# A change to a kernel

A Trainium2 kernel in raw Bass. Each change is traced through the code before it is run; then its result is given, and at the end why.

## The inputs

From the reference program:

~~~python
kernel_name = 'mk_gnn_resnorm_d4_gnn_r64_02f18a'
~~~

The reference program's inputs, by name, type and shape:

~~~text
x: float32 [100000, 64]
src: int32 [50000]
dst: int32 [50000]
edge_attr_32: float32 [50000, 32]
edge_attr_64: float32 [50000, 64]
edge_type_10: int32 [50000]
L0_gnn_W1: float32 [64, 128]
L0_gnn_b1: float32 [128]
L0_gnn_W2: float32 [128, 64]
L0_gnn_b2: float32 [64]
L1_gnn_W_out: float32 [64, 64]
L1_gnn_b_out: float32 [64]
L1_gnn_attn_w: float32 [128]
L1_gnn_res_W: float32 [64, 64]
L1_gnn_res_b: float32 [64]
L2_gnn_relation_weight: float32 [10, 64, 64]
L2_gnn_res_fc_w: float32 [64, 64]
L2_gnn_res_fc2_w: float32 [64, 64]
L3_gnn_mW1: float32 [160, 128]
L3_gnn_mb1: float32 [128]
L3_gnn_mW2: float32 [128, 64]
L3_gnn_mb2: float32 [64]
L3_gnn_uW1: float32 [128, 128]
L3_gnn_ub1: float32 [128]
L3_gnn_uW2: float32 [128, 64]
L3_gnn_ub2: float32 [64]
~~~

## The kernel

This version passes the check below. Parts that the changes do not touch are left out, as marked.

~~~python
from contextlib import ExitStack
import concourse.bass as bass
from concourse import mybir
F32 = mybir.dt.float32
BF16 = mybir.dt.bfloat16
I32 = mybir.dt.int32
F16 = mybir.dt.float16
ALU = mybir.AluOpType
ACT = mybir.ActivationFunctionType
AX_X = mybir.AxisListType.X
P = 128
NODES = 100000
EDGES = 50000
D = 64
HID = 128
DE = 32
RELS = 10
PAIRS = RELS // 2
EPS = 1e-5
SLOPE = 0.01
BLOCKS = 98
# ... lines 22 to 25 left out
TILES = 4
EDGE_BLOCK = TILES * P
SLOTS = BLOCKS * EDGE_BLOCK
COLS = BLOCKS * TILES
# ... lines 30 to 35 left out
CHUNK = 14
# ... lines 37 to 41 left out
class Signal:
    def __init__(self, ctx, nc, name):
        self.sem = ctx.enter_context(nc.semaphore(name))
        self.base, self.step, self.turns = 0, 1, BLOCKS
    def __getitem__(self, n):
        return self.sem
    def part(self, n, k):
        return self.base + self.step * n + k
    def done(self, n):
        return self.part(n, self.step)
# ... lines 52 to 54 left out
    def __init__(self, signal, k):
        self.of, self.k = signal, k
    def __getitem__(self, n):
        return self.of.sem
    def done(self, n):
        return self.of.part(n, self.k)
class Landing:
    def __init__(self, ctx, nc, name, depth):
        self.sems = [ctx.enter_context(nc.semaphore(f"{name}_{k}")) for k in range(depth)]
        self.base, self.step, self.turns, self.depth = [0] * depth, 16, BLOCKS, depth
    def __getitem__(self, n):
        return self.sems[n % self.depth]
    def done(self, n):
        return self.base[n % self.depth] + self.step * (n // self.depth + 1)
# ... lines 69 to 71 left out
    def __init__(self, ctx, nc):
        self.ctx, self.nc, self.made, self.used = ctx, nc, {}, []
        self.phase = 0
    def get(self, name, step=1, turns=BLOCKS):
# ... lines 76 to 95 left out
    def __init__(self, sem):
        self.sem, self.count = sem, 0
# ... lines 98 to 100 left out
GROUP = 7
GROUPS = BLOCKS // GROUP
assert GROUPS * GROUP == BLOCKS
def over_turns(*stages):
    for turn in range(max(lag + blocks for _, lag, blocks in stages)):
        for stage, lag, blocks in stages:
            if 0 <= turn - lag < blocks:
                stage(turn - lag)
# ... lines 109 to 111 left out
def build(nc, ctx, ins, out):
    sig = Signals(ctx, nc)
    def sem(name):
        return ctx.enter_context(nc.semaphore(name))
    def sb(c, name, shape, dt=F32):
        return c.enter_context(nc.sbuf_tensor(f"{name}_{sig.phase}", shape, dt))
    def pb(c, name, shape):
        return c.enter_context(nc.psum_tensor(f"{name}_{sig.phase}", shape, F32))
# ... lines 120 to 139 left out
    ident = sb(ctx, "ident", [P, P])
# ... lines 141 to 149 left out
    w1_2 = sb(ctx, "w1_2", [P, HID])
    b1_col = sb(ctx, "b1_col", [HID, 1])
    w2 = sb(ctx, "w2", [HID, D])
    w2_cen = sb(ctx, "w2_cen", [HID, D])
# ... lines 154 to 167 left out
    u_w1_2 = sb(ctx, "u_w1_2", [P, HID])
    u_w1_low = sb(ctx, "u_w1_low", [P, HID])
    u_b1 = sb(ctx, "u_b1", [HID, 1])
    u_w2_cen = sb(ctx, "u_w2_cen", [HID, D])
    V_B1, V_B2, V_RES, V_OUT, V_UB2, V_MB2 = 0, 128, 192, 256, 320, 384
    split9 = sb(ctx, "split9", [9, 512], BF16)
# ... lines 174 to 183 left out
    inv_last = sb(early, "inv_last", [P, COLS])
# ... lines 185 to 193 left out
    with ExitStack() as c:
# ... lines 195 to 205 left out
        same = [sb(c, f"same{k}", [BLOCKS, EDGE_BLOCK]) for k in range(2)]
# ... lines 207 to 214 left out
        carry = sb(c, "carry", [BLOCKS, 2])
# ... lines 216 to 293 left out
        with nc.Block() as block:
# ... lines 295 to 690 left out
            def _(act):
# ... lines 692 to 696 left out
                for h in range(2):
                    nc.scalar.activation(node_root[:, h * HALF_COLS:(h + 1) * HALF_COLS], count_t[h][:, :], ACT.Sqrt,
                                         bias=ones[:, 0:1]).then_inc(scalar_steps, 1)
# ... lines 700 to 707 left out
        return table[b * EDGE_BLOCK:(b + 1) * EDGE_BLOCK, :].rearrange("(t p) d -> p t d", p=P)
    def cols_of(b):
        return slice(b * TILES, (b + 1) * TILES)
# ... lines 711 to 717 stand in the diff
            gcn, mlp = layer == "gcn", layer in ("gcn", "update")
            self.gcn, self.mlp = gcn, mlp
            tag = "n" if fed_by is None else "s"
            if fed_by is None:
                self.rows = sb(c, "n_rows", [P, AHEAD, ROWS, D])
            self.turned_s = sb(c, f"{tag}_turned_s", [P, 4, 512])
            self.square = sb(c, f"{tag}_square", [P, 2, ROWS, D])
            self.power = sb(c, f"{tag}_power", [P, 2, ROWS])
            self.deviation = sb(c, f"{tag}_deviation", [P, 2, ROWS])
# ... lines 727 to 735 stand in the diff
                self.hidden = sb(c, "n_hidden", [P, 2, 512])
            if gcn:
                self.conv = sb(c, "n_conv", [P, 4, ROWS, D])
                self.wide = sb(c, "n_wide", [P, AHEAD, ROWS, W0])
                self.convolved, self.conv_copied, self.numbered = sig.get("n_convolved"), sig.get("n_conv_copied"), sig.get("n_numbered")
                self.widened = sig.get("n_widened")
                self.conv_stored, self.tabled = sig.landing("n_conv_stored"), sig.landing("n_tabled", 1, AHEAD)
            if fed_by is None:
                self.loaded = sig.landing("n_loaded", 1, AHEAD)
# ... lines 745 to 756 stand in the diff
            if self.gcn:
                if n >= AHEAD:
# ... lines 759 to 767 left out
        def store(self, sp, n):
# ... lines 769 to 772 left out
            to = {"gcn": x1_table, "attention": x2_table, "relations": x3_table}[self.layer]
# ... lines 774 to 801 left out
        def project(self, pe, n):
            pe.wait_ge(self.copied[n], self.copied.done(n))
            if n >= 1:
                pe.wait_ge(self.bent[n - 1], self.bent.done(n - 1))
            if self.mlp:
                weights = w1_2 if self.gcn else u_w1_2
                for odd in range(2):
                    k = slice(odd * D, odd * D + D)
                    last = nc.tensor.matmul(self.hidden_t[:, odd, :], weights[k, :], self.turned_s[k, n % 4, :], start=True, stop=True)
                last.then_inc(self.projected[n], 1)
# ... lines 812 to 817 stand in the diff
                pe.wait_ge(self.ready[n - 2], self.ready.done(n - 2))
            for q in range(ROWS // 2):
                for odd in range(2):
                    last = nc.tensor.matmul(self.sums(n)[:, q // 2, 2 * (q % 2) + odd, :], self.hidden[:, n % 2, odd, q * P:(q + 1) * P],
                                            w2_cen[:, :], start=(q == 0 and odd == 0), stop=True, skip_group_check=True)
            last.then_inc(self.convolved[n], 1)
        def sum_up(self, pe, n):
            if self.gcn:
                pe.wait_ge(self.conv_copied[n], self.conv_copied.done(n))
            elif self.layer == "attention":
                pe.wait_ge(self.copied[n], self.copied.done(n))
# ... lines 829 to 837 stand in the diff
            if self.gcn:
                nc.tensor.matmul(to[:, :], ones3[:, :], b2_wide[:, :, :].rearrange("k j d -> k (j d)"), start=False, stop=False,
# ... lines 840 to 843 left out
            else:
                bias = {"attention": res_wide, "relations": None, "update": ub2_wide}[self.layer]
# ... lines 846 to 865 left out
        def copy(self, act, n):
            act.wait_ge(self.turned[n], self.turned.done(n))
            if n >= 4:
                act.wait_ge(self.summed[n - 4], self.summed.done(n - 4))
            nc.scalar.activation(self.turned_s[:, n % 4, :], self.turned_t[:, :], ACT.Copy).then_inc(self.copied[n], 1)
# ... lines 871 to 894 left out
        def roots(self, act, n):
            act.wait_ge(self.powered[n], self.powered.done(n))
            if n >= 2:
                act.wait_ge(self.inverted[n - 2], self.inverted.done(n - 2))
            nc.scalar.activation(self.deviation[:, n % 2], self.power[:, n % 2], ACT.Sqrt, bias=eps[:, 0:1]).then_inc(self.rooted[n], 1)
# ... lines 900 to 909 left out
        def powers(self, dve, n):
            dve.wait_ge(self.squared[n], self.squared.done(n))
            if n >= 2:
                dve.wait_ge(self.rooted[n - 2], self.rooted.done(n - 2))
            nc.vector.tensor_reduce(self.power[:, n % 2], self.square[:, n % 2], AX_X, ALU.add).then_inc(self.powered[n], 1)
        def invert(self, dve, n):
            dve.wait_ge(self.rooted[n], self.rooted.done(n))
            if n >= 2:
                dve.wait_ge(self.ready[n - 2], self.ready.done(n - 2))
            nc.vector.reciprocal(self.scale[:, n % 2], self.deviation[:, n % 2]).then_inc(self.inverted[n], 1)
# ... lines 920 to 957 left out
                    def load(n):
                        nodes.load(sp, n)
                    def store_table(n):
                        nodes.store_table(sp, n)
                    def store(n):
                        nodes.store(sp, n)
# ... lines 964 to 980 left out
                    def turn(n):
                        nodes.turn(pe, n)
                    def project(n):
                        nodes.project(pe, n)
                    def convolve(n):
                        nodes.convolve(pe, n)
                    def sum_up(n):
                        nodes.sum_up(pe, n)
# ... lines 989 to 996 left out
                    def copy(n):
                        nodes.copy(act, n)
                    def bend(n):
                        nodes.bend(act, n)
                    def squares(n):
                        nodes.squares(act, n)
                    def roots(n):
                        nodes.roots(act, n)
# ... lines 1005 to 1034 left out
                    def powers(n):
                        nodes.powers(dve, n)
                    def invert(n):
                        nodes.invert(dve, n)
                    def scale_rows(n):
                        nodes.scale_rows(dve, n)
# ... lines 1041 to 1051 left out
        def __init__(self, c, width=D, eased=False, masked=True, stored=True, sums=2):
# ... lines 1053 to 1070 left out
        def squares(self, act, n):
            act.wait_ge(self.summed[n], self.summed.done(n))
            if n >= 2:
                act.wait_ge(self.powered[n - 2], self.powered.done(n - 2))
            nc.scalar.activation(self.square[:, n % 2], self.sum_t[n % self.sums][:, :, 0:D], ACT.Square, scale=0.125).then_inc(self.squared[n], 1)
        def powers(self, dve, n):
            dve.wait_ge(self.squared[n], self.squared.done(n))
            if n >= 2:
                dve.wait_ge(self.rooted[n - 2], self.rooted.done(n - 2))
            nc.vector.tensor_reduce(self.power[:, n % 2], self.square[:, n % 2], AX_X, ALU.add).then_inc(self.powered[n], 1)
# ... lines 1081 to 1085 left out
        def roots(self, act, n, eased=False):
# ... lines 1087 to 1093 left out
        def invert(self, dve, n):
            dve.wait_ge(self.rooted[n], self.rooted.done(n))
            if n >= 2:
                dve.wait_ge(self.ready[n - 2], self.ready.done(n - 2))
            nc.vector.reciprocal(self.scale[:, n % 2], self.deviation[:, n % 2]).then_inc(self.inverted[n], 1)
# ... lines 1099 to 1103 left out
        def scale_rows(self, dve, n, masked=True, stored=None):
# ... lines 1105 to 1110 left out
        def store(self, sp, n, to):
            sp.wait_ge(self.ready[n], self.ready.done(n))
            sp.dma_start(to, self.res[:, n % 4]).then_inc(self.stored[n], 16)
        def wait_stored(self, sp):
            for n in range(BLOCKS - 4, BLOCKS):
                sp.wait_ge(self.stored[n], self.stored.done(n))
    def slots_of(g):
        return slice(g * GROUP * EDGE_BLOCK, (g + 1) * GROUP * EDGE_BLOCK)
    def place_of(b):
        return slice(b % GROUP * EDGE_BLOCK, (b % GROUP + 1) * EDGE_BLOCK)
    def by_groups(load):
        def at_turn(n):
# ... lines 1123 to 1125 left out
            elif n % GROUP == GROUP - 2 and n >= GROUP and n // GROUP + 1 < GROUPS:
                load(n // GROUP + 1)
        return at_turn
    def flags_of(table, b, parts):
# ... lines 1130 to 1136 stand in the diff
            same = sb(c, "a_same", [P, 2, GROUP * EDGE_BLOCK], BF16)
            root = sb(c, "a_root", [9, 2, GROUP * EDGE_BLOCK], BF16)
            scan = sb(c, "a_scan", [P, 2, EDGE_BLOCK])
            hidden = sb(c, "a_hidden", [P, 2, EDGE_BLOCK])
# ... lines 1141 to 1148 stand in the diff
            conv_out, terms_out = sig.landing("scaled_out"), sig.landing("rooted_out")
            scaled, index_kept, turned, scanned = sig.get("scaled"), sig.get("index_kept"), sig.get("turned"), sig.get("scanned")
            projected, bent, convolved = sig.get("projected"), sig.get("bent"), sig.get("convolved")
            conv_made, terms_made = sig.get("conv_made"), sig.get("terms_made")
            zeros_set = sem("a_zeros_set")
            with nc.Block() as block:
                @block.gpsimd
                def _(pool):
                    def gather(n):
                        if n >= 4:
                            pool.wait_ge(scaled[n - 4], scaled.done(n - 4))
# ... lines 1160 to 1167 stand in the diff
                            ).then_inc(gathered[n], 16)
                    over_turns((gather, 0, BLOCKS))
                @block.sync
                def _(sp):
                    sp.wait_ge(zeros_set, 1)
                    def load(n):
                        if n >= 4:
                            sp.wait_ge(turned[n - 4], turned.done(n - 4))
                        sp.dma_start(rows[:, n % 4, :, D:P], of_slots(own_scaled, n)).then_inc(own_in[n], 16)
                    def load_flags(g):
# ... lines 1178 to 1180 left out
                        if g >= 2:
                            sp.wait_ge(projected[0], projected.done(g * GROUP - GROUP - 1))
                        sp.dma_start(root[:, g % 2, :], root9[:, slots_of(g)]).then_inc(root_in[g], 16)
                    def load_rooted(n):
                        if n >= 4:
                            sp.wait_ge(terms_made[n - 4], terms_made.done(n - 4))
                        sp.dma_start(rooted[:, n % 4], of_slots(own_rooted, n)).then_inc(rooted_in[n], 16)
                    def store(n):
                        sp.wait_ge(conv_made[n], conv_made.done(n))
# ... lines 1190 to 1202 stand in the diff
                @block.tensor
                def _(pe):
                    def turn(n):
                        pe.wait_ge(own_in[n], own_in.done(n))
                        pe.wait_ge(scaled[n], scaled.done(n))
                        if n >= 2:
                            pe.wait_ge(scanned[n - 2], scanned.done(n - 2))
                        for t in range(TILES):
                            last = nc.tensor.transpose(rows_t[n % 2][:, t * P:(t + 1) * P], rows[:, n % 4, t, :], ident[:, :])
# ... lines 1212 to 1254 stand in the diff
                    dve.wait_ge(zeros_set, 1)
                    def scale(n):
# ... lines 1257 to 1259 left out
                        nc.vector.tensor_tensor(rows[:, n % 4, :, 0:D], got[:, n % 4, :, 0:D],
                                                got[:, n % 4, :, D + 2:D + 3].to_broadcast([P, TILES, D]), ALU.mult).then_inc(scaled[n], 1)
                        nc.vector.tensor_copy(slot_idx[:, :, cols_of(n)], got[:, n % 4, :, D:D + 2].rearrange("p t k -> p k t")
                                              ).then_inc(index_kept[n], 1)
                    def sum_up(n):
                        dve.wait_ge(turned[n], turned.done(n))
                        dve.wait_ge(flags_in[n // GROUP], flags_in.done(n // GROUP))
                        if n >= 2:
                            dve.wait_ge(projected[n - 2], projected.done(n - 2))
                        if n >= 1:
                            dve.wait_ge(scanned[n - 1], scanned.done(n - 1))
                        carry = scan[:, (n - 1) % 2, EDGE_BLOCK - 1:EDGE_BLOCK] if n else 0.0
                        nc.vector.tensor_tensor_scan(scan[:, n % 2, :], same[:, (n // GROUP) % 2, place_of(n)], rows_t[n % 2][:, :], carry,
                                                     ALU.mult, ALU.add).then_inc(scanned[n], 1)
                    def scale_conv(n):
# ... lines 1275 to 1281 stand in the diff
                        dve.wait_ge(rooted_in[n], rooted_in.done(n))
# ... lines 1283 to 1306 stand in the diff
            turned, scanned = sig.get("turned"), sig.get("scanned")
            def block_of(n):
                return BLOCKS - 1 - n
            with nc.Block() as block:
# ... lines 1311 to 1325 left out
                def _(sp):
# ... lines 1327 to 1338 left out
                    def store(n):
                        norm.store(sp, n, of_slots(x1_table, block_of(n)))
                    def load_nodes(n):
                        nodes.load(sp, n)
                    def store_nodes(n):
                        nodes.store(sp, n)
# ... lines 1345 to 1348 left out
                @block.tensor
                def _(pe):
# ... lines 1351 to 1360 stand in the diff
                        pe.wait_ge(root_in[n // GROUP], root_in.done(n // GROUP))
                        if n >= 2:
                            pe.wait_ge(norm.ready[n - 2], norm.ready.done(n - 2))
                        to = norm.sum_t[n % 2]
# ... lines 1365 to 1371 left out
                    def turn_nodes(n):
                        nodes.turn(pe, n)
                    def project_nodes(n):
                        nodes.project(pe, n)
                    def sum_nodes(n):
                        nodes.sum_up(pe, n)
# ... lines 1378 to 1380 left out
                def _(act):
                    def squares(n):
                        norm.squares(act, n)
                    def roots(n):
                        norm.roots(act, n, eased=True)
                    def copy_nodes(n):
                        nodes.copy(act, n)
                    def bend_nodes(n):
                        nodes.bend(act, n)
                    def squares_nodes(n):
                        nodes.squares(act, n)
                    def roots_nodes(n):
                        nodes.roots(act, n)
# ... lines 1394 to 1396 left out
                def _(dve):
                    def sum_up(n):
                        dve.wait_ge(turned[n], turned.done(n))
                        dve.wait_ge(flags_in[n // GROUP], flags_in.done(n // GROUP))
                        if n >= 2:
                            dve.wait_ge(norm.summed[n - 2], norm.summed.done(n - 2))
# ... lines 1403 to 1409 stand in the diff
                    def ease(n):
                        norm.ease(dve, n, eps_deg[:, cols_of(block_of(n))])
                    def invert(n):
                        norm.invert(dve, n)
                    def mask(n):
                        norm.mask(dve, n, is_first[:, cols_of(block_of(n))])
                    def scale(n):
                        norm.scale_rows(dve, n)
                    def powers_nodes(n):
                        nodes.powers(dve, n)
                    def invert_nodes(n):
                        nodes.invert(dve, n)
                    def scale_nodes(n):
                        nodes.scale_rows(dve, n)
# ... lines 1424 to 1426 left out
    class Softmax:
# ... lines 1428 to 1648 left out
        def turn_shares(self, pe, c, free, freed):
# ... lines 1650 to 1652 left out
            for t in range(TILES):
                to = self.share_t[c % 2][:, t, :] if self.share_t else self.small_t[:, 128 + t * self.chunk:128 + (t + 1) * self.chunk]
                last = nc.tensor.transpose(to, self.share[:, t * P:(t + 1) * P], ident[0:self.chunk, 0:self.chunk])
            last.then_inc(self.shares_turned[c], 1)
        def keep_shares(self, dve, c, free, freed):
# ... lines 1658 to 1660 left out
            nc.vector.tensor_copy(self.own_share[:, c % 2], self.small_t[:, 128:128 + TILES * self.chunk].rearrange(
                "p (t r) -> p t r", r=self.chunk)).then_inc(self.shares_kept[c], 1)
        def after(self, lag, stage, eng):
            def at_chunk_end(n):
                if n % self.chunk == self.chunk - 1:
                    stage(eng, n // self.chunk)
            return at_chunk_end, lag, BLOCKS
    def attention_phase():
# ... lines 1669 to 1675 stand in the diff
            source_score = sb(c, "t_source_score", [P, 2, TILES, CHUNK])
# ... lines 1677 to 1683 stand in the diff
            turned, scanned = sig.get("turned", 1, BLOCKS + X), sig.get("scanned", 1, BLOCKS + X)
            cleared = sem("t_cleared")
            with nc.Block() as block:
                @block.gpsimd
                def _(pool):
                    def gather(n):
                        if n >= RING:
                            pool.wait_ge(weighed[n - RING], weighed.done(n - RING))
# ... lines 1692 to 1702 left out
                def _(sp):
                    soft.load_first(sp)
                    sp.wait_ge(cleared, 2)
                    def load(n):
# ... lines 1707 to 1709 left out
                        if n >= 4:
                            sp.wait_ge(scanned[n - 4], scanned.done(n - 4))
                        sp.dma_start(keep[D:P, n % 4, :], flags_of(flags_f[0], n, D)).then_inc(same_in[n], 16)
                    def load_betas(b):
                        sp.wait_ge(soft.beta_out[b // CHUNK], soft.beta_out.done(b // CHUNK))
                        sp.wait_ge(scanned[b + X - 4], scanned.done(b + X - 4))
                        sp.dma_start(keep[0:D, (b + X) % 4, :], flags_of(betas[0], b, D)).then_inc(beta_in[b], 16)
                    def load_soft(n):
                        if n % CHUNK == 0:
# ... lines 1719 to 1727 stand in the diff
                        if n < BLOCKS:
                            pe.wait_ge(own_in[n], own_in.done(n))
# ... lines 1730 to 1739 stand in the diff
                        if n % CHUNK == 0:
                            if n // CHUNK - 1 >= 0:
                                pe.wait_ge(soft.kept[n // CHUNK - 1], soft.kept.done(n // CHUNK - 1))
                        nc.tensor.matmul(soft.score_t[:, :], soft.slide(score_cols, n), scan[:, n % SCANS, :],
# ... lines 1744 to 1751 left out
                    def add_up(b):
                        n = b + X
                        pe.wait_ge(scanned[n], scanned.done(n))
                        if b >= 2:
                            pe.wait_ge(norm.ready[b - 2], norm.ready.done(b - 2))
                        to = norm.sum_t[b % 2]
                        nc.tensor.matmul(to[:, :, :], ones3[:, :], out_wide[:, :, :], start=True, stop=False, skip_group_check=True)
                        for t in range(TILES):
                            k = slice(t * P, (t + 1) * P)
                            nc.tensor.matmul(to[:, t, :], scan[:, n % SCANS, k], w_out_cen[:, :], start=False, stop=False,
                                             skip_group_check=True)
                            last = nc.tensor.matmul(to[:, t, :], scan[:, b % SCANS, k], res_pair[:, 1, :], start=False, stop=True,
# ... lines 1764 to 1771 stand in the diff
                @block.scalar
                def _(act):
                    def keep_chunk(eng, k):
                        soft.keep(eng, k, ACT.Gelu, score_bias[0:CHUNK, 0:1])
                    def squares(n):
# ... lines 1777 to 1783 stand in the diff
                    nc.vector.memset(rows[:, :, :, :], 0.0).then_inc(cleared, 1)
                    nc.vector.memset(scan[0:D, :, :], 0.0).then_inc(cleared, 1)
# ... lines 1786 to 1797 stand in the diff
                        lower, upper = n >= X, n < BLOCKS
                        if lower:
# ... lines 1800 to 1803 left out
                        if n >= SCANS:
                            dve.wait_ge(norm.summed[n - SCANS], norm.summed.done(n - SCANS))
                        if n >= 1:
# ... lines 1807 to 1813 stand in the diff
                    def match_source(n):
                        dve.wait_ge(gathered[n], gathered.done(n))
                        if n >= 2:
                            dve.wait_ge(score_kept[n - 2], score_kept.done(n - 2))
                        nc.vector.tensor_tensor(matched[:, n % 2], got[:, n % RING],
                                                source_row[:, :].unsqueeze(1).to_broadcast([P, TILES, D]), ALU.mult).then_inc(source_matched[n], 1)
                    def keep_score(n):
                        dve.wait_ge(source_matched[n], source_matched.done(n))
                        if n // CHUNK - 2 >= 0:
                            dve.wait_ge(soft.scored[n // CHUNK - 2], soft.scored.done(n // CHUNK - 2))
                        nc.vector.tensor_reduce(source_score[:, (n // CHUNK) % 2, :, n % CHUNK], matched[:, n % 2], AX_X,
                                                ALU.add).then_inc(score_kept[n], 1)
                    def invert(n):
                        norm.invert(dve, n)
                    def mask(n):
# ... lines 1829 to 1841 stand in the diff
        X = CH + 8
        RING, SCANS = X + 4, X + 6
        with ExitStack() as c:
# ... lines 1845 to 1848 left out
            keep = sb(c, "r_keep", [P, 3, EDGE_BLOCK])
            scan = sb(c, "r_scan", [P, SCANS, EDGE_BLOCK])
# ... lines 1851 to 1855 left out
            bent = sb(c, "r_bent", [P, 2, EDGE_BLOCK])
# ... lines 1857 to 1876 left out
            def block_of(n):
                return BLOCKS - 1 - n
# ... lines 1879 to 1935 left out
                    def store(n):
                        norm.store(sp, n, of_slots(x3_table, block_of(n)))
# ... lines 1938 to 2003 left out
                    def turn_shares(eng, k):
                        soft.turn_shares(eng, k, soft.total_entered, k)
# ... lines 2006 to 2037 left out
                    def squares(m):
                        norm.squares(act, m)
                    def roots(m):
                        norm.roots(act, m)
# ... lines 2042 to 2112 left out
                    def powers(m):
                        norm.powers(dve, m)
                    def invert(m):
                        norm.invert(dve, m)
# ... lines 2117 to 2120 left out
                    def keep_shares(eng, k):
                        soft.keep_shares(eng, k, weighed, (k - 1) * CH - 1)
# ... lines 2123 to 2255 left out
                    def bend(n):
                        act.wait_ge(projected[n], projected.done(n))
                        nc.scalar.activation(hidden_t[n % 2][:, :], hidden_t[n % 2][:, :], ACT.Relu, bias=m_b1[:, 0:1]).then_inc(bent[n], 1)
# ... lines 2259 to 2263 left out
                    def squares(n):
                        norm.squares(act, n)
                    def roots(n):
                        norm.roots(act, n)
# ... lines 2268 to 2291 left out
                    def powers(n):
                        norm.powers(dve, n)
                    def invert(n):
                        norm.invert(dve, n)
# ... lines 2296 to 2326 left out
~~~

## The check

Each version is built for the chip and then run in the instruction-level simulator with its race detector on. The run must end, and the outputs must be finite and agree with the reference within bounds. A version can fail by a data race, a semaphore race, a deadlock, NaN or inf, wrong values, a read of memory that it has not written, or a refusal by the build. The simulator fills memory that was never written with NaN and refuses most reads of bytes that still belong to an earlier tile.

## Change 1, to the kernel above

~~~diff
--- before.py
+++ after.py
@@ -711,7 +711,7 @@
     def over_width(v, parts, rows, width):
         return v.unsqueeze(2).to_broadcast([parts, rows, width])
     class Nodes:
-        def __init__(self, c, layer, fed_by=None):
+        def __init__(self, c, layer, fed_by=None, slim=False):
             self.layer, self.fed_by, self.fed = layer, fed_by, None
             if fed_by is not None:
                 fed_by.fed = self
@@ -727,9 +727,10 @@
             self.scale = sb(c, f"{tag}_scale", [P, 2, ROWS])
             self.res = sb(c, f"{tag}_res", [P, 4, ROWS, D])
             self.turned_t = pb(c, f"{tag}_turned_t", [P, 512])
-            self.sum_t = [pb(c, f"{tag}_sum_t{h}", [P, 512]) for h in range(2)]
+            self.deep = 1 if slim else 2
+            self.sum_t = [pb(c, f"{tag}_sum_t{h}", [P, 512]) for h in range(self.deep)]
             if mlp:
-                self.hidden_t = pb(c, "n_hidden_t", [P, 2, 512])
+                self.hidden_t = pb(c, "n_hidden_t", [P, 512] if slim else [P, 2, 512])
                 self.hidden = sb(c, "n_hidden", [P, 2, 2, 512])
             if layer == "relations":
                 self.hidden_t = pb(c, "n_hidden_t", [P, 512])
@@ -745,12 +746,12 @@
             self.stored = sig.landing(f"{tag}_stored")
             self.turned, self.copied = (sig.get("n_turned"), sig.get("n_copied")) if fed_by is None else (sig.get("turned"), sig.get("copied"))
             if layer != "attention":
-                self.projected, self.bent = sig.get("n_projected"), sig.get("n_bent")
+                self.projected, self.bent = sig.get("n_projected", 1 + slim), sig.get("n_bent", 1 + slim)
             self.summed, self.squared = sig.get(f"{tag}_summed"), sig.get(f"{tag}_squared")
             self.powered, self.rooted = sig.get(f"{tag}_powered"), sig.get(f"{tag}_rooted")
             self.inverted, self.ready = sig.get(f"{tag}_inverted"), sig.get(f"{tag}_ready")
         def sums(self, n):
-            return self.sum_t[n % 2][:, :].rearrange("p (g j d) -> p g j d", g=2, d=D)
+            return self.sum_t[n % self.deep][:, :].rearrange("p (g j d) -> p g j d", g=2, d=D)
         def load(self, sp, n):
             if n >= AHEAD:
                 sp.wait_ge(self.turned[n - AHEAD], self.turned.done(n - AHEAD))
@@ -812,6 +813,23 @@
             else:
                 nc.tensor.matmul(self.hidden_t[:, :], fc1_pair[:, :], self.turned_s[:, n % 4, :], start=True,
                                  stop=True).then_inc(self.projected[n], 1)
+        def project_half(self, pe, odd, lag):
+            def at_turn(n):
+                pe.wait_ge(self.copied[n], self.copied.done(n))
+                if odd:
+                    pe.wait_ge(self.bent[n], self.bent.part(n, 1))
+                elif n >= 1:
+                    pe.wait_ge(self.bent[n - 1], self.bent.done(n - 1))
+                k = slice(odd * D, odd * D + D)
+                nc.tensor.matmul(self.hidden_t[:, :], u_w1_2[k, :], self.turned_s[k, n % 4, :], start=True, stop=True).then_inc(self.projected[n], 1)
+            return at_turn, lag, BLOCKS
+        def bend_half(self, act, odd, lag):
+            def at_turn(n):
+                act.wait_ge(self.projected[n], self.projected.part(n, odd + 1))
+                if n >= 2:
+                    act.wait_ge(self.summed[n - 2], self.summed.done(n - 2))
+                nc.scalar.activation(self.hidden[:, n % 2, odd, :], self.hidden_t[:, :], ACT.Relu, bias=u_b1[:, 0:1]).then_inc(self.bent[n], 1)
+            return at_turn, lag, BLOCKS
         def convolve(self, pe, n):
             pe.wait_ge(self.bent[n], self.bent.done(n))
             if n >= 2:
@@ -829,9 +847,9 @@
             else:
                 pe.wait_ge(self.bent[n], self.bent.done(n))
             if not self.gcn:
-                if n >= 2:
-                    pe.wait_ge(self.ready[n - 2], self.ready.done(n - 2))
-            to, rows_s = self.sum_t[n % 2], self.turned_s[:, n % 4]
+                if n >= self.deep:
+                    pe.wait_ge(self.ready[n - self.deep], self.ready.done(n - self.deep))
+            to, rows_s = self.sum_t[n % self.deep], self.turned_s[:, n % 4]
             hidden = self.hidden[:, n % 2] if self.layer in ("relations", "update") else None
             def pair(q):
                 return slice(q * P, (q + 1) * P)
@@ -1130,7 +1148,6 @@
         return table[b * EDGE_BLOCK:(b + 1) * EDGE_BLOCK].partition_broadcast(parts)
     def first_conv_phase():
         with ExitStack() as c:
-            nodes = Nodes(c, "relations")
             got = sb(c, "a_got", [P, 4, TILES, W0])
             rows = sb(c, "a_rows", [P, 4, TILES, P])
             rooted = sb(c, "a_rooted", [P, 4, TILES, D])
@@ -1141,8 +1158,8 @@
             conv = sb(c, "a_conv", [P, 4, TILES, D])
             terms = sb(c, "a_terms", [P, 4, TILES, D])
             rows_t = [pb(c, f"a_rows_t{h}", [P, EDGE_BLOCK]) for h in range(2)]
-            hidden_t = pb(c, "a_hidden_t", [P, EDGE_BLOCK])
-            conv_t = pb(c, "a_conv_t", [P, TILES, D])
+            hidden_t = [pb(c, f"a_hidden_t{h}", [P, EDGE_BLOCK]) for h in range(2)]
+            conv_t = [pb(c, f"a_conv_t{h}", [P, TILES, D]) for h in range(2)]
             gathered = sig.landing("gathered", TILES)
             own_in, rooted_in = sig.landing("own_in"), sig.landing("rooted_in")
             flags_in, root_in = sig.landing("flags_in", 1, 2, GROUPS), sig.landing("root_in", 1, 2, GROUPS)
@@ -1160,8 +1177,8 @@
                         if n >= 4:
                             pool.wait_ge(index_kept[n - 4], index_kept.done(n - 4))
                         for t in range(TILES):
-                            if t == TILES // 2 and n >= 5:
-                                pool.wait_ge(nodes.ready[n - 5], nodes.ready.done(n - 5))
+                            if t == TILES // 2 and n >= 4:
+                                pool.wait_ge(scanned[n - 4], scanned.done(n - 4))
                             nc.gpsimd.indirect_dma_start(
                                 out=got[:, n % 4, t, :], out_offset=None, in_=node_table,
                                 in_offset=bass.IndirectOffsetOnAxis(ap=src_idx[:, n * TILES + t:n * TILES + t + 1], axis=0)
@@ -1190,13 +1207,8 @@
                         sp.dma_start(of_slots(h_table, n), conv[:, n % 4]).then_inc(conv_out[n], 16)
                         sp.wait_ge(terms_made[n], terms_made.done(n))
                         sp.dma_start(of_slots(own_terms, n), terms[:, n % 4]).then_inc(terms_out[n], 16)
-                    def load_nodes(n):
-                        nodes.load(sp, n)
-                    def store_nodes(n):
-                        nodes.store(sp, n)
-                    over_turns((store_nodes, 7, BLOCKS), (store, 7, BLOCKS), (load, 0, BLOCKS), (load_nodes, 0, BLOCKS), (load_rooted, 3, BLOCKS),
+                    over_turns((store, 7, BLOCKS), (load, 0, BLOCKS), (load_rooted, 3, BLOCKS),
                                (by_groups(load_flags), 0, BLOCKS))
-                    nodes.wait_stored(sp)
                     for n in range(BLOCKS - 4, BLOCKS):
                         sp.wait_ge(conv_out[n], conv_out.done(n))
                         sp.wait_ge(terms_out[n], terms_out.done(n))
@@ -1212,43 +1224,27 @@
                         last.then_inc(turned[n], 1)
                     def project(n):
                         pe.wait_ge(root_in[n // GROUP], root_in.done(n // GROUP))
-                        if n >= 1:
-                            pe.wait_ge(bent[n - 1], bent.done(n - 1))
-                        nc.tensor.matmul(hidden_t[:, :], split9[:, V_B1:V_B1 + HID], root[:, (n // GROUP) % 2, place_of(n)], start=True, stop=False)
+                        if n >= 2:
+                            pe.wait_ge(bent[n - 2], bent.done(n - 2))
+                        nc.tensor.matmul(hidden_t[n % 2][:, :], split9[:, V_B1:V_B1 + HID], root[:, (n // GROUP) % 2, place_of(n)], start=True, stop=False)
                         pe.wait_ge(scanned[n], scanned.done(n))
-                        nc.tensor.matmul(hidden_t[:, :], w1_2[:, :], scan[:, n % 2, :], start=False, stop=True).then_inc(projected[n], 1)
+                        nc.tensor.matmul(hidden_t[n % 2][:, :], w1_2[:, :], scan[:, n % 2, :], start=False, stop=True).then_inc(projected[n], 1)
                     def convolve(n):
                         pe.wait_ge(bent[n], bent.done(n))
-                        if n >= 1:
-                            pe.wait_ge(conv_made[n - 1], conv_made.done(n - 1))
+                        if n >= 2:
+                            pe.wait_ge(conv_made[n - 2], conv_made.done(n - 2))
                         for t in range(TILES):
-                            last = nc.tensor.matmul(conv_t[:, t, :], hidden[:, n % 2, t * P:(t + 1) * P], w2_cen[:, 0:D], start=True, stop=True)
+                            last = nc.tensor.matmul(conv_t[n % 2][:, t, :], hidden[:, n % 2, t * P:(t + 1) * P], w2_cen[:, 0:D], start=True, stop=True)
                         last.then_inc(convolved[n], 1)
-                    def turn_nodes(n):
-                        nodes.turn(pe, n)
-                    def project_nodes(n):
-                        nodes.project(pe, n)
-                    def sum_nodes(n):
-                        nodes.sum_up(pe, n)
-                    over_turns((sum_nodes, 2, BLOCKS), (convolve, 3, BLOCKS), (project_nodes, 1, BLOCKS), (turn, 1, BLOCKS),
-                               (turn_nodes, 0, BLOCKS), (project, 2, BLOCKS))
+                    over_turns((convolve, 3, BLOCKS), (turn, 1, BLOCKS), (project, 2, BLOCKS))
                 @block.scalar
                 def _(act):
                     def bend(n):
                         act.wait_ge(projected[n], projected.done(n))
                         if n >= 2:
                             act.wait_ge(convolved[n - 2], convolved.done(n - 2))
-                        nc.scalar.activation(hidden[:, n % 2, :], hidden_t[:, :], ACT.Relu).then_inc(bent[n], 1)
-                    def copy_nodes(n):
-                        nodes.copy(act, n)
-                    def bend_nodes(n):
-                        nodes.bend(act, n)
-                    def squares_nodes(n):
-                        nodes.squares(act, n)
-                    def roots_nodes(n):
-                        nodes.roots(act, n)
-                    over_turns((bend, 3, BLOCKS), (squares_nodes, 2, BLOCKS), (roots_nodes, 2, BLOCKS), (bend_nodes, 1, BLOCKS),
-                               (copy_nodes, 0, BLOCKS))
+                        nc.scalar.activation(hidden[:, n % 2, :], hidden_t[n % 2][:, :], ACT.Relu).then_inc(bent[n], 1)
+                    over_turns((bend, 2, BLOCKS))
                 @block.vector
                 def _(dve):
                     nc.vector.memset(same[D:P, :, :], 0.0).then_inc(zeros_set, 1)
@@ -1275,7 +1271,7 @@
                         dve.wait_ge(convolved[n], convolved.done(n))
                         if n >= 4:
                             dve.wait_ge(conv_out[n - 4], conv_out.done(n - 4))
-                        nc.vector.tensor_tensor(conv[:, n % 4], conv_t[:, :, :], over_width(inv_last[:, cols_of(n)], P, TILES, D),
+                        nc.vector.tensor_tensor(conv[:, n % 4], conv_t[n % 2][:, :, :], over_width(inv_last[:, cols_of(n)], P, TILES, D),
                                                 ALU.mult).then_inc(conv_made[n], 1)
                     def add_terms(n):
                         dve.wait_ge(conv_made[n], conv_made.done(n))
@@ -1283,24 +1279,17 @@
                         if n >= 4:
                             dve.wait_ge(terms_out[n - 4], terms_out.done(n - 4))
                         nc.vector.tensor_tensor(terms[:, n % 4], conv[:, n % 4], rooted[:, n % 4], ALU.add).then_inc(terms_made[n], 1)
-                    def powers_nodes(n):
-                        nodes.powers(dve, n)
-                    def invert_nodes(n):
-                        nodes.invert(dve, n)
-                    def scale_nodes(n):
-                        nodes.scale_rows(dve, n)
-                    over_turns((powers_nodes, 2, BLOCKS), (scale_conv, 3, BLOCKS), (add_terms, 3, BLOCKS), (invert_nodes, 2, BLOCKS),
-                               (scale_nodes, 2, BLOCKS), (sum_up, 1, BLOCKS), (scale, 0, BLOCKS))
+                    over_turns((scale_conv, 3, BLOCKS), (add_terms, 3, BLOCKS), (sum_up, 1, BLOCKS), (scale, 0, BLOCKS))
             sig.end_phase()
     def second_conv_phase():
         with ExitStack() as c:
-            nodes = Nodes(c, "update")
+            nodes = Nodes(c, "relations")
             norm = SlotNorm(c, eased=True)
             rows = sb(c, "b_rows", [P, 4, TILES, P])
             same = sb(c, "b_same", [P, 2, GROUP * EDGE_BLOCK], BF16)
             root = sb(c, "b_root", [9, 2, GROUP * EDGE_BLOCK], BF16)
             scan = sb(c, "b_scan", [P, 2, EDGE_BLOCK])
-            rows_t = pb(c, "b_rows_t", [P, EDGE_BLOCK])
+            rows_t = [pb(c, f"b_rows_t{h}", [P, EDGE_BLOCK]) for h in range(2)]
             gathered = sig.landing("gathered", TILES)
             own_in = sig.landing("own_in")
             flags_in, root_in = sig.landing("flags_in", 1, 2, GROUPS), sig.landing("root_in", 1, 2, GROUPS)
@@ -1351,10 +1340,10 @@
                     def turn(n):
                         pe.wait_ge(gathered[n], gathered.done(n))
                         pe.wait_ge(own_in[n], own_in.done(n))
-                        if n >= 1:
-                            pe.wait_ge(scanned[n - 1], scanned.done(n - 1))
+                        if n >= 2:
+                            pe.wait_ge(scanned[n - 2], scanned.done(n - 2))
                         for t in range(TILES):
-                            last = nc.tensor.transpose(rows_t[:, t * P:(t + 1) * P], rows[:, n % 4, t, :], ident[:, :])
+                            last = nc.tensor.transpose(rows_t[n % 2][:, t * P:(t + 1) * P], rows[:, n % 4, t, :], ident[:, :])
                         last.then_inc(turned[n], 1)
                     def add_up(n):
                         pe.wait_ge(scanned[n], scanned.done(n))
@@ -1403,7 +1392,7 @@
                         if n >= 1:
                             dve.wait_ge(scanned[n - 1], scanned.done(n - 1))
                         carry = scan[:, (n - 1) % 2, 0:1] if n else 0.0
-                        nc.vector.tensor_tensor_scan(scan[:, n % 2, ::-1], same[:, (n // GROUP) % 2, place_of(block_of(n))][:, ::-1], rows_t[:, ::-1], carry,
+                        nc.vector.tensor_tensor_scan(scan[:, n % 2, ::-1], same[:, (n // GROUP) % 2, place_of(block_of(n))][:, ::-1], rows_t[n % 2][:, ::-1], carry,
                                                      ALU.mult, ALU.add).then_inc(scanned[n], 1)
                     def powers(n):
                         norm.powers(dve, n)
@@ -1669,7 +1658,8 @@
         X = CHUNK + 11
         RING, SCANS = X + 4, X + 4
         with ExitStack() as c:
-            soft = Softmax(c, CHUNK, False, True)
+            nodes = Nodes(c, "update", slim=True)
+            soft = Softmax(c, CHUNK, False, False)
             norm = SlotNorm(c)
             got = sb(c, "t_got", [P, RING, TILES, D])
             matched = sb(c, "t_matched", [P, 2, TILES, D])
@@ -1677,7 +1667,7 @@
             rows = sb(c, "t_rows", [P, 3, TILES, P])
             keep = sb(c, "t_keep", [P, 4, EDGE_BLOCK])
             scan = sb(c, "t_scan", [P, SCANS, EDGE_BLOCK])
-            rows_t = [pb(c, f"t_rows_t{h}", [P, EDGE_BLOCK]) for h in range(2)]
+            rows_t = pb(c, "t_rows_t", [P, EDGE_BLOCK])
             gathered = sig.landing("gathered", TILES)
             own_in, same_in, beta_in = sig.landing("own_in"), sig.landing("same_in"), sig.landing("beta_in")
             score_kept, weighed, source_matched = sig.get("score_kept"), sig.get("weighed"), sig.get("source_matched")
@@ -1719,9 +1709,14 @@
                             soft.load(sp, n // CHUNK)
                     def store(n):
                         norm.store(sp, n, of_slots(x2_table, n))
-                    over_turns((load, 0, BLOCKS), (load_soft, 0, BLOCKS), soft.after(11, soft.store_betas, sp), (load_betas, X, BLOCKS),
-                               (store, X + 5, BLOCKS))
+                    def load_nodes(n):
+                        nodes.load(sp, n)
+                    def store_nodes(n):
+                        nodes.store(sp, n)
+                    over_turns((load, 0, BLOCKS), (load_nodes, 0, BLOCKS), (load_soft, 0, BLOCKS), soft.after(11, soft.store_betas, sp),
+                               (load_betas, X, BLOCKS), (store_nodes, 7, BLOCKS), (store, X + 5, BLOCKS))
                     norm.wait_stored(sp)
+                    nodes.wait_stored(sp)
                 @block.tensor
                 def _(pe):
                     def turn(n):
@@ -1730,10 +1725,10 @@
                         if n >= X:
                             if n >= X:
                                 pe.wait_ge(weighed[n - X], weighed.done(n - X))
-                        if n >= 2:
-                            pe.wait_ge(scanned[n - 2], scanned.done(n - 2))
+                        if n >= 1:
+                            pe.wait_ge(scanned[n - 1], scanned.done(n - 1))
                         for t in range(TILES):
-                            last = nc.tensor.transpose(rows_t[n % 2][:, t * P:(t + 1) * P], rows[:, n % 3, t, :], ident[:, :])
+                            last = nc.tensor.transpose(rows_t[:, t * P:(t + 1) * P], rows[:, n % 3, t, :], ident[:, :])
                         last.then_inc(turned[n], 1)
                     def match(n):
                         pe.wait_ge(scanned[n], scanned.done(n))
@@ -1764,8 +1759,13 @@
                                                     skip_group_check=True)
                         last.then_inc(norm.summed[b], 1)
                     def turn_shares(eng, k):
-                        soft.turn_shares(eng, k, weighed, (k - 1) * CHUNK - 1)
-                    over_turns((turn, 1, BLOCKS + X), (add_up, X + 2, BLOCKS), (match, 2, BLOCKS),
+                        soft.turn_shares(eng, k, soft.total_entered, k)
+                    def turn_nodes(n):
+                        nodes.turn(pe, n)
+                    def sum_nodes(n):
+                        nodes.sum_up(pe, n)
+                    over_turns((turn, 1, BLOCKS + X), nodes.project_half(pe, 0, 1), (add_up, X + 2, BLOCKS), (match, 2, BLOCKS),
+                               (sum_nodes, 2, BLOCKS), nodes.project_half(pe, 1, 1), (turn_nodes, 0, BLOCKS),
                                soft.after(4, soft.turn_ends, pe), soft.after(5, soft.turn_peaks, pe),
                                soft.after(8, soft.turn_sums, pe), soft.after(9, soft.turn_totals, pe),
                                soft.after(11, turn_shares, pe))
@@ -1777,7 +1777,14 @@
                         norm.squares(act, n)
                     def roots(n):
                         norm.roots(act, n)
-                    over_turns((roots, X + 3, BLOCKS), (squares, X + 2, BLOCKS),
+                    def copy_nodes(n):
+                        nodes.copy(act, n)
+                    def squares_nodes(n):
+                        nodes.squares(act, n)
+                    def roots_nodes(n):
+                        nodes.roots(act, n)
+                    over_turns(nodes.bend_half(act, 0, 1), (roots, X + 3, BLOCKS), (squares, X + 2, BLOCKS), (squares_nodes, 2, BLOCKS),
+                               nodes.bend_half(act, 1, 1), (roots_nodes, 2, BLOCKS), (copy_nodes, 0, BLOCKS),
                                soft.after(3, keep_chunk, act), soft.after(7, soft.weigh, act))
                 @block.vector
                 def _(dve):
@@ -1786,12 +1793,12 @@
                     dve.wait_ge(cleared, 2)
                     def weigh(b):
                         n = b + X
-                        dve.wait_ge(soft.shares_turned[b // CHUNK], soft.shares_turned.done(b // CHUNK))
+                        dve.wait_ge(soft.shares_kept[b // CHUNK], soft.shares_kept.done(b // CHUNK))
                         dve.wait_ge(gathered[b], gathered.done(b))
                         if n >= 3:
                             dve.wait_ge(turned[n - 3], turned.done(n - 3))
                         nc.vector.tensor_tensor(rows[:, n % 3, :, 0:D], got[:, b % RING, :, 0:D],
-                                                soft.share_t[(b // CHUNK) % 2][:, :, b % CHUNK:b % CHUNK + 1].to_broadcast([P, TILES, D]),
+                                                soft.own_share[:, (b // CHUNK) % 2, :, b % CHUNK:b % CHUNK + 1].to_broadcast([P, TILES, D]),
                                                 ALU.mult).then_inc(weighed[b], 1)
                     def sum_up(n):
                         dve.wait_ge(turned[n], turned.done(n))
@@ -1807,7 +1814,7 @@
                             dve.wait_ge(scanned[n - 1], scanned.done(n - 1))
                         k = slice(0 if lower else D, P if upper else D)
                         carry = scan[k, (n - 1) % SCANS, EDGE_BLOCK - 1:EDGE_BLOCK] if n else 0.0
-                        nc.vector.tensor_tensor_scan(scan[k, n % SCANS, :], keep[k, n % 4, :], rows_t[n % 2][k, :], carry,
+                        nc.vector.tensor_tensor_scan(scan[k, n % SCANS, :], keep[k, n % 4, :], rows_t[k, :], carry,
                                                      ALU.mult, ALU.add).then_inc(scanned[n], 1)
                     def powers(n):
                         norm.powers(dve, n)
@@ -1829,13 +1836,21 @@
                         norm.mask(dve, n, is_last[:, cols_of(n)])
                     def scale(n):
                         norm.scale_rows(dve, n)
-                    over_turns((invert, X + 3, BLOCKS), (weigh, X, BLOCKS), (sum_up, 1, BLOCKS + X), (match_source, 1, BLOCKS), (mask, X + 3, BLOCKS),
+                    def keep_shares(eng, k):
+                        soft.keep_shares(eng, k, weighed, (k - 1) * CHUNK - 1)
+                    def powers_nodes(n):
+                        nodes.powers(dve, n)
+                    def invert_nodes(n):
+                        nodes.invert(dve, n)
+                    def scale_nodes(n):
+                        nodes.scale_rows(dve, n)
+                    over_turns((powers_nodes, 2, BLOCKS), (invert, X + 3, BLOCKS), (weigh, X, BLOCKS), (sum_up, 1, BLOCKS + X), (invert_nodes, 2, BLOCKS), (scale_nodes, 2, BLOCKS), (match_source, 1, BLOCKS), (mask, X + 3, BLOCKS),
                                (scale, X + 3, BLOCKS), (powers, X + 2, BLOCKS), (keep_score, 1, BLOCKS),
                                soft.after(4, soft.raise_rows, dve), soft.after(5, soft.run_peaks, dve),
                                soft.after(6, soft.enter_peaks, dve), soft.after(6, soft.raise_all, dve), soft.after(6, soft.soften, dve),
                                soft.after(8, soft.sum_rows, dve), soft.after(9, soft.copy_fades, dve),
                                soft.after(9, soft.run_totals, dve), soft.after(10, soft.enter_totals, dve),
-                               soft.after(10, soft.sum_all, dve), soft.after(10, soft.share_out, dve))
+                               soft.after(10, soft.sum_all, dve), soft.after(10, soft.share_out, dve), soft.after(11, keep_shares, dve))
             sig.end_phase()
     def relation_phase():
         CH = 7
~~~

### Trace

1. Hunks in order.
 - `Nodes` gains `slim`: one `sum_t`, a one-bank `hidden_t`, and `n_projected`/`n_bent` with step 2. `sums` and `sum_up` use `% self.deep`.
 - New `project_half` and `bend_half` stages.
 - First conv phase loses its nodes. `hidden_t` and `conv_t` become pairs, the mid-gather wait moves to `scanned[n - 4]`, and bend's lag goes from 3 to 2.
 - Second conv phase takes `Nodes(c, "relations")` and a paired `rows_t`.
 - Attention phase gains slim update nodes, `Softmax(c, CHUNK, False, False)`, a single `rows_t`, shares read from `own_share`, and node stages on SP, PE, ACT and DVE.

2. Step-2 counts. `part(n, k)` is base + 2n + k and `done(n)` is base + 2n + 2. For n = 0, half 0 raises projected to 1 and `bend_half` waits part(0, 1) = 1. It raises bent to 1, and half 1 waits `bent.part(n, 1)` = 1. Half 1 gives projected 2 and bent 2. At n = 1 half 0 waits `bent.done(0)` = 2. At n = 97 the last bent value is 196. Each hidden half is read before the single bank is overwritten, so the counts agree.

3. First conv phase. Does bend at lag 2 still have its input? In PE turn t the order is convolve(t-3), turn(t-1), project(t-2). project(0) at turn 2 waits `scanned[0]`, which DVE produces in turn 1. bend(0) in ACT turn 2 follows. convolve(0) at turn 3 waits `bent[0]`. bend(2) waits `convolved[0]`, issued in PE turn 3; ACT turn 4 runs after that. project(2) overwrites `hidden_t[0]` after `bent[0]`, and convolve(2) overwrites `conv_t[0]` after `conv_made[0]`. sum_up(2) waits `projected[0]` before reusing scan half 0. No cycle. `over_turns((bend, 2, BLOCKS))` passes one stage tuple, as the gather call does.

4. `conv_t` is 4 × 64 × 4 = 1024 bytes per partition, half a bank. Could both halves share a bank while PE writes one and DVE reads the other? The Trainium skill's PSUM page says such access in one bank and quadrant collides. Whether `psum_tensor` pads to a bank is not printed, so this stays possible only.

5. The mid-gather wait on `scanned[n - 4]`: gather(4) waits for scanned[0], which needs turned[0], scaled[0] and gathered[0]. All precede gather 4, so that wait closes.

6. Second conv phase: the relations nodes take turned_t, two sums and one hidden bank, four in all; `rows_t` takes two. turn(2) waits scanned[0] and the scan reads `rows_t[n % 2]`, so each bank is reused after its reader. The old update nodes took five plus one `rows_t`, so the sum is unchanged.

7. Attention node slots. `sum_up(n)` waits `ready[n - 1]` with `deep` 1; ready comes from DVE one turn earlier. `bend_half` waits `summed[n - 2]` before rewriting `hidden[:, n % 2]`. These match the depths. The single `rows_t` is guarded by `scanned[n - 1]`, and that scan is at DVE turn n, before PE turn n + 1.

8. Shares: `weigh(b)` waits `shares_kept[b // CHUNK]`, and `keep_shares` is at lag 11, last in DVE's turn. For chunk 0 this is turn 13 + 11 = 24. X = 14 + 11 = 25, so weigh(0) is at turn 25. `own_share` is thus filled one turn before its first read.

9. Next, the order of each queue within attention turn t.
 - PE: turn(t-1), project_half 0 (t-1), add_up, match(t-2), sum_nodes(t-2), project_half 1 (t-1), turn_nodes(t), then soft stages.
 - ACT: bend_half 0 (t-1), roots, squares, squares_nodes(t-2), bend_half 1 (t-1), roots_nodes(t-2), copy_nodes(t), then `soft.after(3, keep_chunk, act)`.

 Waits sit in each engine's own stream, so a blocked wait holds everything after it.

10. Ordinary turn, t = 5. half 0 (4) waits copied[4] from ACT turn 4. match(3) waits scanned[3]. sum_nodes(3) waits bent[3] and ready[2]. half 1 (4) waits bend half 0 of ACT turn 5, which needs half 0 and summed[2]. ACT squares_nodes(3) follows sum_nodes(3). This turn completes.

11. Chunk-boundary turn. match contains `if n % CHUNK == 0:` and `pe.wait_ge(soft.kept[n // CHUNK - 1], ...)`. For n = 14 it waits kept[0], in PE turn 14 + 2 = 16. Which stage produces kept[0]? `keep_chunk` calls `soft.keep(eng, k, ACT.Gelu, ...)` on ACT. With lag 3 and chunk end n = 13 it runs in ACT turn 16, as the last part of that turn. The body of `keep` is left out, but it is the stage that reads the score bank, and `kept` is its signal by name; `shares_kept` is separate.

12. Can ACT reach keep_chunk(0) in turn 16 while PE stands at match(14)? bend_half 0 (15) needs projected.part(15, 1) = base + 31, given by half 0 (15), ahead of match(14). roots and squares are not active, since X + 2 = 27. Then squares_nodes(14) needs the node sum of 14, from sum_nodes(14), which PE issues after match(14). Independently, bend_half 1 (15) executes `act.wait_ge(self.projected[n], self.projected.part(n, odd + 1))`, base + 32, given only by project_half 1 (15), also after match(14) on PE.

13. So PE waits for kept[0], ACT waits for projected base + 32, and each producer is behind the other's wait. Before the change ACT's list held only roots and squares ahead of keep_chunk, with squares fed by add_up, which precedes match. Hence no cycle existed there. No other engine raises `n_projected`.

14. Weighing. The cycle at turn 16 holds on every schedule, since it comes from program order on two queues. The half-bank `conv_t` pair is only possible, and the SBUF total cannot be formed from the printed lines. The forecast is a hang in the attention phase, with PE at match(14) and ACT before the first keep_chunk.

Verdict before the run: it deadlocks (chance of passing: 4 in 100).

### Result

The version deadlocked.

~~~text
DeadlockException: Deadlock detected!
simulate(): machine quiescent with 9 timeline(s) still parked — deadlock:
  Core 0: PE waits for ACT, ACT waits for PE.
  Core 0: PE is stuck at I-34414 (Matmult, kernel.py:1738): f_scalar (Sem205) is 0 and must be >= 1. ACT I-39013 (Activation, kernel.py:1500) would add 1, but comes 9 instructions after I-39001, where ACT is stuck; 83 more instructions would add to it.
  Core 0: ACT is stuck at I-39001 (EventSemaphore, just before kernel.py:911): n_summed (Sem141) is 210 and must be >= 211. PE I-34429 (Matmult, kernel.py:881) would add 1, but comes 14 instructions after I-34414, where PE is stuck; 83 more instructions would add to it.
  Core 0: PL is stuck at I-31535 (EventSemaphore, just before kernel.py:1687): weighed (Sem215) is 0 and must be >= 1. DVE I-41375 (TensorTensor, kernel.py:1800) would add 1, but comes 128 instructions after I-41164, where DVE is stuck; 195 more instructions would add to it.
  Core 0: DVE is stuck at I-41164 (EventSemaphore, just before kernel.py:932): n_squared (Sem142) is 210 and must be >= 211. ACT I-39002 (Activation, kernel.py:911) would add 1, but comes 1 instruction after I-39001, where ACT is stuck; 83 more instructions would add to it.
  Core 0: SP is stuck at I-32709 (DMACopy, kernel.py:1699): turned (Sem151) is 310 and must be >= 311. PE I-34444 (Matmult, kernel.py:1731) would add 1, but comes 26 instructions after I-34414, where PE is stuck; 317 more instructions would add to it.
~~~

## Why change 1 failed

Another version passed the same check. Against the failing version:

~~~diff
--- before.py
+++ after.py
@@ -1713,8 +1713,8 @@
                         nodes.load(sp, n)
                     def store_nodes(n):
                         nodes.store(sp, n)
-                    over_turns((load, 0, BLOCKS), (load_nodes, 0, BLOCKS), (load_soft, 0, BLOCKS), soft.after(11, soft.store_betas, sp),
-                               (load_betas, X, BLOCKS), (store_nodes, 7, BLOCKS), (store, X + 5, BLOCKS))
+                    over_turns((store_nodes, 5, BLOCKS), (load, 0, BLOCKS), (load_nodes, 0, BLOCKS), (load_soft, 0, BLOCKS), soft.after(11, soft.store_betas, sp),
+                               (load_betas, X, BLOCKS), (store, X + 5, BLOCKS))
                     norm.wait_stored(sp)
                     nodes.wait_stored(sp)
                 @block.tensor
@@ -1783,9 +1783,9 @@
                         nodes.squares(act, n)
                     def roots_nodes(n):
                         nodes.roots(act, n)
-                    over_turns(nodes.bend_half(act, 0, 1), (roots, X + 3, BLOCKS), (squares, X + 2, BLOCKS), (squares_nodes, 2, BLOCKS),
+                    over_turns(soft.after(3, keep_chunk, act), nodes.bend_half(act, 0, 1), (roots, X + 3, BLOCKS), (squares, X + 2, BLOCKS), (squares_nodes, 2, BLOCKS),
                                nodes.bend_half(act, 1, 1), (roots_nodes, 2, BLOCKS), (copy_nodes, 0, BLOCKS),
-                               soft.after(3, keep_chunk, act), soft.after(7, soft.weigh, act))
+                               soft.after(7, soft.weigh, act))
                 @block.vector
                 def _(dve):
                     nc.vector.memset(rows[:, :, :, :], 0.0).then_inc(cleared, 1)
~~~

PE and ACT wait on each other in turn 16 of the attention phase.

On PE, `match(14)` (14 + 2 = 16) executes `pe.wait_ge(soft.kept[n // CHUNK - 1], ...)` for chunk 0. That is the stuck Matmult, with f_scalar at 0. On ACT, `keep_chunk` for chunk 0 (13 + 3 = 16) stands behind the node stages. `squares_nodes(14)` stops there: n_summed is 210 = 196 + 14 and must reach 211. Its producer, `sum_nodes(14)`, comes after `match` in PE's list, 14 instructions on. DVE (n_squared), SP (turned) and Pool (weighed) then starve.

Moving `soft.after(3, keep_chunk, act)` to the head of ACT's list cures it. The rule comes from the code's wait order on two in-order queues and is confirmed by the message. The PSUM page states strict FIFO for ScalarE and program-order MATMULs, so a chip would hang too.

The `store_nodes` hunk likely removes a second cycle, not run. `res` has four slots, so `scale_nodes(21)` in DVE turn 23 likely needs `stored[17]`. At lag 7 that store is in SP turn 24, behind `store_betas`, which likely waits for `share_out`, later in DVE turn 23. At lag 5 it comes in turn 22.

The trace in hindsight. The forecast was right. Steps 11 and 12 decided it: `match(14)` against the late `keep_chunk`, with `squares_nodes(14)` blocked on the node sum.

Step 13 is false in "ACT waits for projected base + 32": ACT stopped earlier, at `squares_nodes(14)`, on n_summed 210 against 211, and `bend_half` 1 (15) was not reached.

Step 2's counts, "last bent value is 196" among them, leave out the base that its own formula names; the last is base + 196. The order it draws from them stands.

Step 11 took the producer of `kept` from its name, as `keep` is left out; the message's ACT Activation supports it. Step 4's half-bank doubt concerns `conv_t`, which the passing version keeps; that settles nothing for a chip. The steps did not follow SP's `store_nodes` order, the likely second cycle.

To carry over. When stages are added to per-engine turn lists, check at each chunk boundary that a once-per-chunk producer does not stand behind new waits whose producers follow its consumer on the other engine.
